# A change to a kernel

A Trainium2 kernel in raw Bass. Each change is traced through the code before it is run; then its result is given, and at the end why.

## The inputs

From the reference program:

~~~python
kernel_name = 'mk_xattn_seq_d1_seqx_r4_59fe81'
~~~

The reference program's inputs, by name, type and shape:

~~~text
x: float32 [2, 1024, 256]
ctx_1024: float32 [2, 77, 256]
L0_xattn_Wq_s: float32 [16, 256, 16]
L0_xattn_bq_s: float32 [16, 16]
L0_xattn_Wk_s: float32 [16, 256, 16]
L0_xattn_bk_s: float32 [16, 16]
L0_xattn_Wv_s: float32 [16, 256, 16]
L0_xattn_bv_s: float32 [16, 16]
L0_xattn_W1: float32 [256, 256]
L0_xattn_b1: float32 [256]
L0_xattn_g1: float32 [256]
L0_xattn_be1: float32 [256]
L0_xattn_Wq_c: float32 [16, 256, 16]
L0_xattn_bq_c: float32 [16, 16]
L0_xattn_Wk_c: float32 [16, 256, 16]
L0_xattn_bk_c: float32 [16, 16]
L0_xattn_Wv_c: float32 [16, 256, 16]
L0_xattn_bv_c: float32 [16, 16]
L0_xattn_W2: float32 [256, 256]
L0_xattn_b2: float32 [256]
L0_xattn_g2: float32 [256]
L0_xattn_be2: float32 [256]
L0_xattn_g3: float32 [256]
L0_xattn_be3: float32 [256]
L0_xattn_Wf1: float32 [256, 1024]
L0_xattn_bf1: float32 [1024]
L0_xattn_Wf2: float32 [1024, 256]
L0_xattn_bf2: float32 [256]
~~~

## The kernel

This version passes the check below. Parts that the changes do not touch are left out, as marked.

~~~python
from contextlib import ExitStack
import concourse.bass as bass
from concourse import mybir
ALU = mybir.AluOpType
ACT = mybir.ActivationFunctionType
AX = mybir.AxisListType
F32 = mybir.dt.float32
F32R = mybir.dt.float32r
BF16 = mybir.dt.bfloat16
P = 128
B, T, C, H, D = 2, 1024, 256, 16, 16
S_CTX = 77
FF = 4 * C
EPS = 1e-5
HI, LO = 0, 1
PASSES = [(HI, HI), (HI, LO), (LO, HI)]
KC = C // P
CHUNK = 512
CT = CHUNK // P
NCH = B * T // CHUNK
TILES = T // P
GH = 4
NG = B * H // GH
GW = GH * D
PARTS = 3
QP = [0, 0, 0, 1, 1, 2]
KP = [0, 1, 2, 0, 1, 0]
ROWS = D * len(QP)
Q_RUNS = [(0, 0, 3), (3, 1, 2), (5, 2, 1)]
K_RUNS = [(0, 0, 3), (3, 0, 2), (5, 0, 1)]
ROWS_S = ROWS + PARTS
SCALE = float(D) ** 0.5
NEG = -1e30
BANK = 512
M_BANKS = 3
S_BANKS = 3
P_SLOTS = 3
BQ_S, BK_S, BQ_C, BK_C, G1, BE1, G2, BE2, G3, BE3, BF1 = 0, 2, 4, 6, 8, 10, 12, 14, 16, 18, 20
NCOLS = 20 + FF // P
BV_S, B1, BV_C, B2, BF2 = range(5)
W1, WQ_C, W2 = 0, C, 2 * C
class Attention:
    def __init__(self, causal, keys, slots, before):
# ... lines 44 to 56 left out
        if causal:
            self.units = [(ui, h, k) for ui, (_, width) in enumerate(self.steps)
                          for h in range(GH) for k in range(-(-width // BANK))]
        else:
            self.units = [(0, h, k) for k in range(T // BANK) for h in range(GH)]
        self.pieces, self.product_at = [], {}
        if causal:
            for ui, (tiles, _) in enumerate(self.steps):
                self.pieces.append((ui, [(n, bank) for n, tile in enumerate(tiles)
                                         for bank in range(tile[1] // BANK, 2)]))
                to = (ui + 1) % self.n_steps
# ... lines 68 to 83 left out
        self.before = before
    def first_unit(self, ui):
        return sum(u[0] < ui for u in self.units)
    def unit_width(self, u):
        ui, _, k = self.units[u]
        return min(BANK, self.steps[ui][1] - k * BANK)
    def units_to(self, g, ui=0):
        return self.unit0 + g * len(self.units) + self.first_unit(ui)
    def pieces_to(self, g, n=0):
        return self.piece0 + g * self.n_pieces + n
    def step_end(self, g, u):
        ui = self.units[u][0]
        return ui if u + 1 == len(self.units) or self.units[u + 1][0] != ui else None
    def probs_slot(self, g, ui):
        return (self.n_steps * g + ui + (not self.causal)) % P_SLOTS
    def slot_free(self, g, ui):
        step = self.n_steps * g + ui - P_SLOTS
        if step >= 0:
            return self.pieces_to(step // self.n_steps, sum(p[0] <= step % self.n_steps for p in self.pieces))
        if not self.before:
            return 0
        b = self.before
        last = max(n for n in range(NG * b.n_steps) if n % P_SLOTS == self.probs_slot(g, ui))
        return b.pieces_to(last // b.n_steps, sum(p[0] <= last % b.n_steps for p in b.pieces))
    def spread(self, costs):
        total, at, out = sum(costs), 0.0, []
        for c in costs:
            out.append(at / total)
            at += c
        return out
    def place(self, events, starts, length, chunk_starts, shifts):
        unit_at = self.spread([self.unit_width(u) + BANK for u in range(len(self.units))])
        chunk_at = self.spread([nh * w + 64 for _, _, nh, _, w in self.chunks])
        for g in range(NG):
            for c in range(len(self.chunks)):
                events.append((chunk_starts[g] + length * chunk_at[c], 0, ("chunk", self, g, c)))
            events.append((shifts[g], 0, ("shift", self, g)))
            for u in range(len(self.units)):
                t = starts[g] + length * unit_at[u]
                events.append((t, 1, ("score", self, g, u)))
                if u in self.product_at:
                    lag, n = self.product_at[u]
                    if g >= lag:
                        events.append((t, 2, ("product", self, g - lag, n)))
SELF = Attention(True, T, slots=(0, 1, 2), before=None)
CROSS = Attention(False, S_CTX, slots=(2, 0, 3, 1, 4), before=SELF)
USES = ("chunk", "shift", "rows", "turn", "qproj")
SELF_US, CROSS_US = 26.0, 6.5
END = NG * SELF_US
SELF_EARLY = [14, 18, 22, 26, 30, 36, 44]
def order():
    events = []
    starts = [g * SELF_US for g in range(NG)]
    SELF.place(events, starts, SELF_US, [t - 1.35 * SELF_US for t in starts], [t - 0.23 * SELF_US for t in starts])
    crossed = [END + CROSS_US * g + (END_GAP if g >= NG // B else 0.0) for g in range(NG)]
    leads = [17.0, 17.0, 15.0, 13.0, 13.0, 14.0, 15.0, 16.0]
    CROSS.place(events, crossed, CROSS_US, [t - a for t, a in zip(crossed, leads)],
                [t - a + CROSS_US + 1.8 for t, a in zip(crossed, leads)])
    def add(t, *what):
        events.append((t, 3, what))
    add(crossed[0] + 0.45 * CROSS_US, "product", SELF, NG - 1, SELF.n_pieces - 1)
    for g in range(NG):
        after = starts[g + 1] if g + 1 < NG else END
        add(after + (5.4 if g + 1 < NG else 3.2), "copy", SELF, g, 0)
        add(after + (5.5 if g + 1 < NG else 4.6), "packed", SELF, g)
        if g % 2:
            at = after + (10.1 if g + 1 < NG else 8.0)
            add(at, "inverted", SELF, g)
            add(at + 0.1, "stored", SELF, g)
            add(at + 0.1, "spread", SELF, g)
            add(at + 8.8, "divided", SELF, g)
    for g in range(NG):
        nxt = crossed[g] + CROSS_US
        add(nxt - 0.07 * CROSS_US, "product", CROSS, g, 0)
        if g + 1 < NG:
            add(nxt + 0.45 * CROSS_US, "product", CROSS, g, 1)
    for g in range(NG - 1):
        nxt = crossed[g] + CROSS_US
        for n in range(2):
            add(nxt + (0.46 + 0.5 * n) * CROSS_US, "copy", CROSS, g, n)
        if g < NG - 2:
            add(nxt + 1.1 * CROSS_US, "packed", CROSS, g)
        if g % 2 and g < NG - 3:
            add(nxt + 1.6 * CROSS_US, "inverted", CROSS, g)
            add(nxt + 1.62 * CROSS_US, "stored", CROSS, g)
            add(nxt + 1.64 * CROSS_US, "spread", CROSS, g)
            add(nxt + 2.9 * CROSS_US, "divided", CROSS, g)
    add(crossed[-1] + CROSS_US, "stored", CROSS, NG - 3)
    add(crossed[-1] + CROSS_US, "spread", CROSS, NG - 3)
    add(crossed[-1] + CROSS_US - 0.2, "inverted", CROSS, NG - 3)
    for n, t in enumerate([5.2 * SELF_US, 5.8 * SELF_US, END + 17.0, END + 20.0]):
        for half in range(2):
            add(t + 1.5 * half, "rows", SELF, n, half)
        add(t + 6.0, "norm", SELF, n)
    for n, t in enumerate([6.25 * SELF_US, 6.6 * SELF_US, END + 24.5, END + 28.0]):
        for kc in range(KC):
            add(t + 0.4 * kc, "turn", SELF, n, kc)
        for hh in range(2):
            add(t + 3.0 + 1.0 * hh, "qproj", SELF, n, hh)
            add(t + 5.0 + 1.0 * hh, "second", SELF, n, hh)
    for n, t in enumerate([END + 9.0, END + 13.0, END + 33.0, END + 37.0]):
        add(t, "bias", SELF, n)
    for g, t in enumerate([7.1 * SELF_US, 7.15 * SELF_US, 7.2 * SELF_US, END + 0.5]):
        add(t, "load", CROSS, g)
    for g in range(NG // B, NG):
        add(END + 35.5 + 0.1 * g, "load", CROSS, g)
    w2 = END + 47.0
    for n in range(2):
        for half in range(2):
            add(w2 + 4.0 * n + 1.5 * half, "rows", CROSS, n, half)
        add(w2 + 8.0 + 4.0 * n, "norm", CROSS, n)
    add(END + 34.5, "raw", SELF, 0)
    events.sort(key=lambda e: e[:2])
    stream = [what for _, _, what in events] + [("product", CROSS, NG - 1, 1)]
    uses = [what for what in stream if what[0] in USES]
    count, kept = 0, []
    for what in stream:
        if what[0] in USES:
            kept.append(("use", what[1], count, what))
            count += 1
        else:
            kept.append(what)
    return kept, uses
END_GAP = 32.0
STREAM, RING = order()
USE_AT = {what: i for i, what in enumerate(RING)}
def dve_uses(use):
    return sum(what[0] != "turn" for what in RING[:use + 1])
ACT_NORMS = [0, 1, 2, 3, 2 * NCH, 2 * NCH + 1]
def at_least(eng, sem, value):
    if not isinstance(value, int) or value > 0:
        eng.wait_ge(sem, value)
def build(nc, x, w_qkv, w_ctx, w_mid, w_f1, w_f2, ctx_t, cols, rows, out):
    x_d = x.rearrange("b t c -> (b t) c").rearrange("(n p) c -> p n c", p=P)
    out_d = out.rearrange("b t c -> (b t) c").rearrange("(n p) c -> p n c", p=P)
    q_dram = nc.dram_tensor("q_parts", (PARTS, NG, GW, T), BF16).ap()
    k_dram = nc.dram_tensor("k_parts", (PARTS, NG, GW, T), BF16).ap()
    qc_dram = nc.dram_tensor("qc_parts", (PARTS, NG, GW, T), BF16).ap()
    recip_dram = nc.dram_tensor("recip_rows", (2, NG // 2, 2 * GH, T), F32).ap()
    kc_dram = nc.dram_tensor("kc_parts", (PARTS, NG, GW, S_CTX), BF16).ap()
    with ExitStack() as ctx:
        def sb(name, shape, dt=F32):
            return ctx.enter_context(nc.sbuf_tensor(name, shape, dt))
        def sem(name):
            return ctx.enter_context(nc.semaphore(name))
        xs = sb("xs", [P, NCH * CT, C])
        wmid = sb("wmid", [P, KC, 3 * C])
        col = sb("col", [P, NCOLS])
        row = sb("row", [P, 5, C])
        identf = sb("identf", [P, P])
        identb = sb("identb", [P, P], BF16)
        maskb = sb("maskb", [P, P], BF16)
        neghalf = sb("neghalf", [P, CT])
        arena_h = sb("arena_h", [P, NG // 2 * T])
        heads_out = arena_h[:, :].rearrange("p (g t) -> p g t", g=NG // 2)
        recips = sb("recips", [P, T])
        sums = sb("sums", [P, 2 * GH * T // P])
# ... lines 241 to 244 left out
        with ExitStack() as self_only:
            arena_v = self_only.enter_context(nc.sbuf_tensor("arena_v", [P, NG * TILES * GW], F32))
# ... lines 247 to 252 left out
        with ExitStack() as between:
            xn_mid = between.enter_context(nc.sbuf_tensor("xn_mid", [P, 2, KC, CHUNK], F32))
# ... lines 255 to 271 left out
        with ExitStack() as attention_only:
            stacks = attention_only.enter_context(nc.sbuf_tensor("stacks", [ROWS_S, 6, GH, T], BF16))
            arena_p = attention_only.enter_context(nc.sbuf_tensor("arena_p", [P, P_SLOTS * GH * T], F32))
# ... lines 275 to 285 left out
        def scratch(*shape):
            n = 1
            for s in shape:
                n *= s
            a = arena_p[:, at[0]:at[0] + n]
            at[0] += n
            names = "abcd"[:len(shape)]
            if len(shape) == 1:
                return a
            return a.rearrange("p (" + " ".join(names) + ") -> p " + " ".join(names),
                               **{k: s for k, s in zip(names, shape)})
        xn_t = scratch(2, KC, CHUNK)
        rest = scratch(4, CHUNK)
        full = rest[:, 0:2, :]
        rest_mid = arena_v[:, 0:4 * CHUNK].rearrange("p (a b) -> p a b", a=4)
        def normed_t(k, kc):
            return xn_mid[:, k % 2, kc, :] if NCH <= k < 2 * NCH else xn_t[:, k % 2, kc, :]
        ps = ctx.enter_context(nc.psum_tensor("ps", [P, 8, 512], F32))
        acc = ps[:, 6:8, :].rearrange("p b (j c) -> p (b j) c", c=C)
        out_region = ps[:, 6:8, :].rearrange("p b n -> p (b n)")
        def m_bank(use):
            return ps[:, S_BANKS + use % M_BANKS, :]
# ... lines 308 to 319 left out
        half_in = sem("half_in")
        parts_out = [sem(f"parts_out{s}") for s in range(4)]
        wf1_halves, wf2_halves = sem("wf1_halves"), sem("wf2_halves")
        wqkv_halves, xn_low_a = sem("wqkv_halves"), sem("xn_low_a")
# ... lines 324 to 342 left out
        scores, exps, pv = sem("scores"), sem("exps"), sem("pv")
# ... lines 344 to 346 left out
        for n in range(NCH):
            if n + 2 < NCH:
                a_order.append(("w", 2 * NCH + n + 2))
            a_order.append(("f", n))
        a_at = {key: i for i, key in enumerate(a_order)}
        U_KC, U_QC, U_H = 4 * NCH, 4 * NCH + 2, 4 * NCH + 2 + 2 * NCH
        def split_unit(u):
            if u < U_KC:
                n, s = divmod(u, 4)
                dst, c0 = (k_dram, BK_S) if s % 2 else (q_dram, BQ_S)
                hh = s // 2
            elif u < U_QC:
                hh = u - U_KC
                d = [kc_dram[:, 4 * b + 2 * hh:4 * b + 2 * hh + 2, :, :] for b in range(B)]
                return B * S_CTX, BK_C + hh, [(a.rearrange("p g r t -> (g r) p t"), b * S_CTX, S_CTX)
                                              for b, a in enumerate(d)]
            else:
                n, hh = divmod(u - U_QC, 2)
                dst, c0 = qc_dram, BQ_C
            b, t0 = n // 2, (n % 2) * CHUNK
            a = dst[:, 4 * b + 2 * hh:4 * b + 2 * hh + 2, :, t0:t0 + CHUNK]
            return CHUNK, c0 + hh, [(a.rearrange("p g r t -> (g r) p t"), 0, CHUNK)]
        def parts_landed(u):
            return 16 * sum(2 if U_KC <= v < U_QC else 1 for v in range(u % 4, u + 1, 4))
        def rest_of(u, width):
            return (rest_mid if u >= U_QC else rest)[:, u % 4, 0:width]
        def qproj_use(u):
            return USE_AT["qproj", SELF, (u - U_QC) // 2, u % 2]
        def split_from(u, width):
            return m_bank(qproj_use(u))[:, 0:width] if u >= U_QC else ps[:, unit_bank(u), 0:width]
        def unit_bank(u):
            if u < U_KC:
                return (2, 6, 7, 2)[u % 4]
            return (2, 6)[u % 2]
        def pack_sums(eng, a, s, g):
            eng.wait_ge(s.out_copied, a.n_copies * (g + 1))
            at_least(eng, s.recips_stored, 16 * (g // 2))
            if a.before and g < 2:
                eng.wait_ge(of[a.before].recips_stored, 16 * (NG // 2))
            r0 = GW * (g % 2)
            eng.dma_start(sums[r0:r0 + GW, :],
                          out_t[1::2 * D, g % 2, :].rearrange("h (s c) -> h s c", c=sums.shape[1]))\
                .then_inc(s.sums_in[g % 2], 16)
        def pack_heads(eng, a, s, g):
            eng.wait_ge(s.out_copied, a.n_copies * (g + 1))
            r0 = GW * (g % 2)
            eng.dma_start(heads_out[r0:r0 + GW, g // 2, :],
                          out_t[0::2, g % 2, :])\
                .then_inc(s.heads_in[g % 2], 16)
        block = ctx.enter_context(nc.Block())
        @block.sync
        def _(sp):
# ... lines 399 to 401 left out
            for n in range(1, NCH):
                sp.dma_start(xs[:, n * CT:(n + 1) * CT, :], x_d[:, n * CT:(n + 1) * CT, :]).then_inc(x_in[n], 16)
                if n == 1:
                    sp.dma_start(row[:, :, :], rows.rearrange("(o r) c -> o r c", o=1).to_broadcast([P, 5, C]))\
                        .then_inc(row_in, 16)
            sp.dma_start(wctx[:, :, :], w_ctx.rearrange("(k p) n -> p k n", p=P)).then_inc(ctx_in, 16)
            sp.dma_start(ctxt[:, :, :], ctx_t.rearrange("(k p) n -> p k n", p=P)).then_inc(ctx_in, 16)
            sp.dma_start(wmid[:, :, :], w_mid.rearrange("(k p) n -> p k n", p=P)).then_inc(mid_in, 16)
            def store_parts(u):
                width, _, dsts = split_unit(u)
                sp.wait_ge(split_p, u + 1)
                for dst, c0, w in dsts:
                    sp.dma_start(dst, parts[:, u % 4, :, c0:c0 + w]).then_inc(parts_out[u % 4], 16)
            def load_blocks(src, dst, which, gs, arrived, lo=0, hi=None, blks=range(len(QP))):
                for blk in blks:
                    r0, n = next((b * D + blk - b, n) for b, _, n in Q_RUNS if b <= blk < b + n)
                    sp.dma_start(dst[r0:r0 + (D - 1) * n + 1:n, :, lo:hi],
                                 src[which[blk], gs, :, lo:hi].rearrange("g (d h) t -> d g h t", d=D))\
                        .then_inc(arrived, 16)
            def load_half(half):
                lo, hi = half * CHUNK, (half + 1) * CHUNK
                arrived = S1.q_in[0] if half else half_in
                for slot in range(2):
                    sp.wait_ge(parts_out[slot], parts_landed(4 * half + slot))
                load_blocks(q_dram, q_stack[:, 0, :, :], QP, slice(0, 1), arrived, lo, hi)
                load_blocks(k_dram, k_self[:, 0, :, :], KP, slice(0, 1), arrived, lo, hi)
            def load_run(src, dst, g, arrived, blk, part, n, same):
                rows_of = src[part:part + (1 if same else n), g, :, :].rearrange("p (d h) t -> d p (h t)", d=D)
                sp.dma_start(dst[blk * D:(blk + n) * D, :, :].rearrange("p h t -> p (h t)"),
                             rows_of.to_broadcast([D, n, GH * T]) if same else rows_of).then_inc(arrived, 16)
            def load_stacks(a, g, runs=range(2 * len(Q_RUNS))):
                s, slot = of[a], a.slots[g % a.nb]
                if a.causal:
                    if g >= a.nb:
                        sp.wait_ge(scores, SELF.units_to(g - a.nb + 1))
                elif g < a.nb:
                    held = max(n for n in range(NG) if n % SELF.nb == slot % SELF.nb)
                    sp.wait_ge(scores, SELF.units_to(held + 1))
                else:
                    sp.wait_ge(scores, CROSS.units_to(g - a.nb + 1))
                for n in runs:
                    if n < len(Q_RUNS):
                        load_run(q_dram if a.causal else qc_dram, q_stack[0:ROWS, slot, :, :], g, s.q_in[g % a.nb],
                                 *Q_RUNS[n], True)
                    elif a.causal:
                        load_run(k_dram, k_self[0:ROWS, slot, :, :], g, s.q_in[g % a.nb],
                                 *K_RUNS[n - len(Q_RUNS)], False)
            def load_shift(a, g, use):
                sp.wait_ge(use_read, dve_uses(use))
                for k in range(PARTS):
                    n = GH * TILES
                    dst = q_stack[ROWS + k:ROWS + k + 1, a.slots[g % a.nb], :, :]
                    sp.dma_start(dst.rearrange("o h (i t) -> o (h i) t", t=P), shift_t[k * n:(k + 1) * n, :])\
                        .then_inc(of[a].shift_in[g % a.nb], 16)
            def store_recips(a, g):
                s = of[a]
                sp.wait_ge(s.recips_done, g // 2 + 1)
                dst = recip_dram[0 if a.causal else 1, g // 2]
                sp.dma_start(dst.rearrange("h (s c) -> (h s) c", c=sums.shape[1]), sums[:, :])\
                    .then_inc(s.recips_stored, 16)
            def spread_recips(a, g):
                s = of[a]
                dst = recip_dram[0 if a.causal else 1, g // 2]
                sp.wait_ge(s.recips_stored, 16 * (g // 2 + 1))
                at_least(sp, s.heads_done, g // 2)
                if a.before and g < 2:
                    sp.wait_ge(of[a.before].heads_done, NG // 2)
                sp.dma_start(recips[:, :], dst.rearrange("h (o t) -> h o t", o=1).to_broadcast([2 * GH, D, T]))\
                    .then_inc(s.recips_in, 16)
            def self_loads(g, u):
                if g == NG - 1 and SELF.step_end(g, u) == 1:
                    sp.wait_ge(S1.v_set, NG)
                    sp.dma_start(wf2, w_f2.rearrange("(k p) n -> p k n", p=P)).then_inc(ff_in, 16)
                if g and u < 2 * len(Q_RUNS):
                    if g - 1 + SELF.nb < NG:
                        load_stacks(SELF, g - 1 + SELF.nb, [u])
                    if g == NG - 2:
                        sp.wait_ge(scores, SELF.units_to(NG - 2))
                        load_blocks(kc_dram, k_ctx.rearrange("p g h t -> p (g h) t"), KP, slice(0, NG), S2.k_in,
                                    blks=[u])
            def attention():
                for op, a, *what in STREAM:
                    if op == "use" and what[1][0] == "shift":
                        load_shift(a, what[1][2], what[0])
                    elif op == "packed":
                        pack_sums(sp, a, of[a], *what)
                        pack_heads(sp, a, of[a], *what)
                    elif op == "stored":
                        store_recips(a, *what)
                    elif op == "spread":
                        spread_recips(a, *what)
                    elif op == "score" and a.causal:
                        self_loads(*what)
                    elif op == "second":
                        store_parts(U_QC + 2 * what[0] + what[1])
                    elif op == "load":
                        wait_parts(U_QC + NCH if what[0] < NG // B else U_H)
                        load_stacks(a, *what)
                    elif op == "raw":
                        sp.wait_ge(split_p, U_H)
                        sp.dma_start(wf1, w_f1.rearrange("(k p) n -> p k n", p=P)).then_inc(ff_in, 16)
                pack_sums(sp, CROSS, S2, NG - 2)
                pack_heads(sp, CROSS, S2, NG - 2)
                pack_heads(sp, CROSS, S2, NG - 1)
                store_recips(CROSS, NG - 1)
                spread_recips(CROSS, NG - 1)
            def wait_parts(units):
                for slot in range(4):
                    sp.wait_ge(parts_out[slot], parts_landed(max(u for u in range(units) if u % 4 == slot)))
            for u in range(U_QC):
                if u in (NCH, 2 * NCH):
                    load_half(u // NCH - 1)
                if u == 3 * NCH:
                    wait_parts(2 * NCH)
                    load_stacks(SELF, 1)
                store_parts(u)
            load_stacks(SELF, 2)
            wait_parts(U_QC)
            attention()
            for n in range(NCH):
                for half in range(2):
                    sp.wait_ge(acc_read, 2 * a_at["f", n] + half + 1)
                    t0 = n * CT + 2 * half
                    sp.dma_start(out_d[:, t0:t0 + 2, :], xs[:, t0:t0 + 2, :]).then_inc(out_done, 16)
            sp.wait_ge(out_done, 16 * 2 * NCH)
        @block.gpsimd
        def _(pool):
            c = [0]
            def made(ins, n=1):
                ins.then_inc(consts, 1)
                c[0] += 1
# ... lines 533 to 557 left out
            def add_bias(k):
                n = k % NCH
                r = (B1, B2, BF2)[k // NCH]
                pool.wait_ge(ln_done, CT * (k + 1))
                if k == 0:
                    pool.wait_ge(row_in, 16)
                for j in range(CT):
                    xt = xs[:, n * CT + j, :]
                    ins = pool.tensor_tensor(xt, xt, row[:, r, :], ALU.add)
                ins.then_inc(bias_added, 1)
            def third_parts(*units):
                for u in units:
                    width, _, _ = split_unit(u)
                    p = parts[:, u % 4, :, 0:width]
                    pool.wait_ge(split_b, u + 1)
                    pool.tensor_tensor(p[:, 2, :], rest_of(u, width), p[:, 1, :], ALU.subtract)\
                        .then_inc(split_p, 1)
            def weight_halves(high, low, w, done):
                pool.tensor_copy(high, w).then_inc(done, 1)
                pool.wait_ge(done, 1)
                pool.tensor_tensor(low, w, high, ALU.subtract).then_inc(done, 1)
            def set_v(g):
                pool.wait_ge(acc_read, 2 * a_at["v", 1 + 2 * (g // (NG // B))] + 2)
                if g > 1:
                    pool.wait_ge(pv, SELF.pieces_to(g - 1))
                pool.tensor_copy(v_group[:, g % 2, :, :, 0::2],
                                 v_self[:, g, :, :].rearrange("p i (h d) -> p i h d", d=D)).then_inc(S1.v_set, 1)
            def set_v_ctx():
                pool.wait_ge(acc_read, 2 * a_at["vc", 0] + 2)
                pool.wait_ge(pv, SELF.pieces_to(NG - 1))
                pool.wait_ge(S1.masked, SELF.kt * (NG - 1) + 1)
                pool.memset(v_group[64:P, 0, :, :, :], 0.0).then_inc(S2.v_set, 1)
                pool.wait_ge(S2.v_set, 1)
                pool.memset(v_group[0:S_CTX, 0, :, :, 1::2], 1.0).then_inc(S2.v_set, 1)
                pool.tensor_copy(v_group[0:S_CTX, 0, :, :, 0::2],
                                 v_ctx[:, :, :].rearrange("p g (h d) -> p g h d", d=D)).then_inc(S2.v_set, 1)
# ... lines 594 to 607 left out
            def mask(g, ui):
                pool.wait_ge(exps, SELF.units_to(g, ui + 1))
                for i, q0, w, off in SELF.steps[ui][0]:
                    blk = probs[:, SELF.probs_slot(g, ui), :, off:off + P]
                    pool.affine_select(out=blk, in_=blk, compare_op=ALU.is_ge, fill=0.0, base=0,
                                       pattern=[[0, GH], [1, P]], channel_multiplier=-1).then_inc(S1.masked, 1)
            def attention():
                set_v(0)
                for op, a, *what in STREAM:
                    if op == "use" and what[1][0] == "chunk" and what[1][3] + 1 == len(a.chunks):
                        split_shift(a, what[1][2])
                        if not a.causal and what[1][2] == NG - 1:
                            pool.wait_ge(ff_in, 32)
                            weight_halves(*wf1r, wf1, wf1_halves)
                    elif op == "norm":
                        ln_root((NCH if a.causal else 2 * NCH) + what[0])
                    elif op == "bias":
                        add_bias(NCH + what[0])
                    elif op == "second":
                        third_parts(U_QC + 2 * what[0] + what[1])
                    elif op == "score" and a.causal and a.step_end(*what) is not None:
                        mask(what[0], a.step_end(*what))
                        if a.step_end(*what) == 0:
# ... lines 631 to 635 left out
            def low_half(k):
                for kc in range(KC):
                    pool.wait_ge(tp_read, 2 * k + kc + 1)
                    pool.tensor_tensor(xn_r[:, LO, k % 2, kc, :], xn_t[:, k % 2, kc, :], xn_r[:, HI, k % 2, kc, :],
                                       ALU.subtract).then_inc(xn_low_a, 1)
# ... lines 641 to 657 left out
            pool.wait_ge(consts, 9)
            third_parts(*range(12, U_QC))
            pool.wait_ge(acc_full, 2 * a_at["v", NCH - 1] + 2)
            pool.wait_ge(split_p, U_QC)
            made(pool.memset(probs[64:P, 2, :, SELF.steps[2][1]:T], 0.0))
            pool.wait_ge(consts, 10)
# ... lines 664 to 673 left out
        def _(act):
            def copy_half(k, kc, bank):
# ... lines 676 to 682 left out
                if kc == 0 and 2 * NCH + 2 <= k:
                    act.wait_ge(ring_full, U_QC + 8 * (k - 2 * NCH - 2) + 8)
                    act.wait_ge(xn_low, KC * (k - 2 * NCH - 1))
                if kc == 0 and 2 <= k < NCH:
# ... lines 687 to 694 left out
            def copy_norm(k):
                for kc in range(KC):
                    copy_half(k, kc, ps[:, kc, :])
            def first_part(u):
                width, c, _ = split_unit(u)
                if u < U_QC:
                    act.wait_ge(ring_full, u + 1)
                else:
                    act.wait_ge(use_full, dve_uses(qproj_use(u)))
                if u >= 4:
                    act.wait_ge(parts_out[u % 4], parts_landed(u - 4))
                nc.scalar.activation(parts[:, u % 4, 0, 0:width], split_from(u, width), ACT.Identity,
                                     bias=col[:, c:c + 1]).then_inc(split_a, 1)
            def second_part(u):
                width, _, _ = split_unit(u)
                if u < U_QC:
                    act.wait_ge(split_v, u + 1)
                else:
                    act.wait_ge(use_read, dve_uses(qproj_use(u)))
                nc.scalar.activation(parts[:, u % 4, 1, 0:width], rest_of(u, width), ACT.Copy)\
                    .then_inc(split_b, 1)
            def split(units):
                first_part(units[0])
                for u, after in zip(units, units[1:]):
                    first_part(after)
                    second_part(u)
                second_part(units[-1])
            def exp(a, g, u):
                ui, h, k = a.units[u]
                unit, width = a.units_to(g) + u, a.unit_width(u)
                if u == 0 or a.units[u - 1][0] != ui:
                    at_least(act, pv, a.slot_free(g, ui))
                act.wait_ge(scores, unit + 1)
                nc.scalar.activation(probs[0:a.kp, a.probs_slot(g, ui), h, k * BANK:k * BANK + width],
                                     ps[0:a.kp, unit % S_BANKS, 0:width], ACT.Exp, scale=SCALE).then_inc(exps, 1)
            def copy_out(a, g, n):
                s = of[a]
                act.wait_ge(pv, a.pieces_to(g, (n + 1) * a.n_pieces // a.n_copies))
                if n == 0:
                    at_least(act, s.sums_in[g % 2], 16 * (g // 2))
                    at_least(act, s.heads_in[g % 2], 16 * (g // 2))
                    if a.before and g < 2:
                        act.wait_ge(of[a.before].sums_in[g], 16 * (NG // 2))
                        act.wait_ge(of[a.before].heads_in[g], 16 * (NG // 2))
                w = T // a.n_copies
                nc.scalar.activation(out_t[:, g % 2, n * w:(n + 1) * w], out_region[:, n * w:(n + 1) * w],
                                     ACT.Copy).then_inc(s.out_copied, 1)
# ... lines 742 to 759 left out
            def apply_norm(k):
                p = k % 2
                act.wait_ge(ln_rstd, k + 1)
                if k >= 2:
                    act.wait_ge(tp_full, 2 * (k - 2) + 2)
                for j in range(CT):
                    nc.scalar.activation(xn[:, p, j, :], xs[:, k % NCH * CT + j, :], ACT.Identity,
                                         scale=rstd[:, p, j:j + 1], bias=neg_mean[:, p, j:j + 1]).then_inc(ln_done, 1)
# ... lines 768 to 779 left out
            split(range(4 * (NCH - 1), U_QC))
            act.wait_ge(split_p, U_QC)
            act.wait_ge(acc_full, 2 * a_at["vc", 0] + 2)
            act.wait_ge(tp_full, 2 * NCH)
            attention()
            apply_norm(2 * NCH + 1)
            def hidden(n):
                if n:
                    act.wait_ge(acc_full, 2 * a_at["f", n - 1] + 2)
                for f in range(FF // P):
                    u = U_H + n * (FF // P) + f
                    act.wait_ge(ring_full, u + 1 - 2 * NCH)
                    nc.scalar.activation(hid_r[:, HI, f, :], ps[:, 2 + u % 4, :], ACT.Relu,
                                         bias=col[:, BF1 + f:BF1 + f + 1]).then_inc(hid_full, 1)
                    at_least(act, hid_low, u - U_H - 1)
                    nc.scalar.activation(full[:, u % 2, :], ps[:, 2 + u % 4, :], ACT.Relu,
                                         bias=col[:, BF1 + f:BF1 + f + 1]).then_inc(hid_done, 1)
# ... lines 797 to 801 left out
        def _(pe):
            def turn_norm(k):
                i, p = k, k % 2
                pe.wait_ge(ln_done, CT * (k + 1))
                for kc in range(KC):
                    at_least(pe, tp_read, 2 * (i - 1) + kc + 1)
                    for j in range(CT):
                        ins = nc.tensor.transpose(ps[:, kc, j * P:(j + 1) * P], xn[:, p, j, kc * P:(kc + 1) * P],
                                                  identf[:, :])
                    ins.then_inc(tp_full, 1)
            def ring_free(u):
# ... lines 813 to 823 left out
                elif u - 4 >= U_H:
                    pe.wait_ge(hid_done, u - 4 - U_H + 1)
            def project(u, k, weights, rhs, width, n_terms=KC):
                ring_free(u)
                for t in range(n_terms):
                    ins = nc.tensor.matmul(ps[:, unit_bank(u), 0:width], weights(t), rhs(t),
                                           start=(t == 0), stop=(t == n_terms - 1))
                ins.then_inc(ring_full, 1)
            def rows_product(key, lhs_t, rhs, n_k):
                i = a_at[key]
                for half in range(2):
                    at_least(pe, acc_read, 2 * (i - 1) + half + 1)
                    if key[0] == "v":
                        pe.wait_ge(split_v, 4 * key[1] + 2 + half)
                    for j in (2 * half, 2 * half + 1):
                        for k in range(n_k):
                            ins = nc.tensor.matmul(acc[:, j, :], lhs_t(k, j), rhs(k), start=(k == 0),
                                                   stop=(k == n_k - 1))
                    ins.then_inc(acc_full, 1)
# ... lines 843 to 858 left out
            def context():
# ... lines 860 to 864 left out
                pe.wait_ge(acc_read, 2 * i)
                pe.wait_ge(split_v, U_QC)
                for b in range(B):
                    for kc in range(KC):
# ... lines 869 to 871 left out
            def k_rows(a, n, g, h, lo):
                at = (g * GH + h) * S_CTX
                return k_self[0:n, a.slots[g % a.nb], h, lo:lo + P] if a.causal else k_ctx_row[0:n, at:at + P]
# ... lines 875 to 897 left out
            def shift_rows(use, a, g):
                pe.wait_ge(shift_step, 5 * (a.group0 + g + 1))
                dst = m_bank(use).bitcast(BF16)[0:PARTS * GH * TILES, 0:P]
                return nc.tensor.transpose(dst, shift[:, :, :].rearrange("p a b -> p (a b)"), identb[:, :])
            def rows(use, a, n, half):
                b, t0 = n // 2, n % 2 * CHUNK + 2 * half * P
                pe.wait_ge(of[a].heads_done, KC * (b + 1))
                if a.causal and n == 0:
                    pe.wait_ge(mid_in, 16)
                w0 = W1 if a.causal else W2
                for j in range(2):
                    for kc in range(KC):
                        ins = nc.tensor.matmul(m_bank(use)[:, j * C:(j + 1) * C],
                                               heads_out[:, KC * b + kc, t0 + j * P:t0 + (j + 1) * P],
                                               wmid[:, kc, w0:w0 + C], start=(kc == 0), stop=(kc == KC - 1))
                return ins
            def turn(use, n, kc):
                pe.wait_ge(ln_done, CT * (NCH + n + 1))
                for j in range(CT):
                    ins = nc.tensor.transpose(m_bank(use)[:, j * P:(j + 1) * P],
                                              xn[:, n % 2, j, kc * P:(kc + 1) * P], identf[:, :])
                return ins
            def qproj(use, n, hh):
                pe.wait_ge(tp_read, 2 * (NCH + n) + 2)
                for kc in range(KC):
                    ins = nc.tensor.matmul(m_bank(use), wmid[:, kc, WQ_C + hh * P:WQ_C + (hh + 1) * P],
                                           normed_t(NCH + n, kc), start=(kc == 0), stop=(kc == KC - 1))
                return ins
# ... lines 926 to 966 left out
            def bank_free(use):
                if use < M_BANKS:
                    return
                held = RING[use - M_BANKS]
                if held[0] == "turn":
                    pe.wait_ge(tp_read, 2 * (NCH + held[2]) + held[3] + 1)
                else:
                    pe.wait_ge(use_read, dve_uses(use - M_BANKS))
            def attention(lo, hi=None):
                for op, a, *what in STREAM[lo:hi]:
# ... lines 977 to 980 left out
                    elif op == "use":
# ... lines 982 to 987 left out
                        elif kind == "rows":
                            rows(use, a, *which).then_inc(use_full, 1)
                        elif kind == "turn":
                            turn(use, *which).then_inc(tp_full, 1)
# ... lines 992 to 1002 left out
            attention(SELF_EARLY[5], SELF_EARLY[6])
            pe.wait_ge(split_v, U_QC)
            pe.wait_ge(acc_read, 2 * a_at["vc", 0] + 2)
            pe.wait_ge(consts, 9)
            attention(SELF_EARLY[6], -1)
            pe.wait_ge(exps, CROSS.units_to(NG))
            def heads_product(k, s, w0):
                b, t0 = k % NCH // 2, k % 2 * CHUNK
                pe.wait_ge(s.heads_done, KC * (b + 1))
                rows_product(("w", k), lambda kc, j: heads_out[:, KC * b + kc, t0 + j * P:t0 + (j + 1) * P],
                             lambda kc: wmid[:, kc, w0:w0 + C], KC)
# ... lines 1014 to 1017 left out
            def feed_out(n):
                pe.wait_ge(hid_low, (FF // P) * (n + 1))
                if n == 0:
                    pe.wait_ge(wf2_halves, 2)
                    pe.wait_ge(S2.out_copied, CROSS.n_copies * NG)
                terms = [(k, hw, hx) for k in range(FF // P) for hx, hw in PASSES]
                rows_product(("f", n), lambda t, j: hid_r[:, terms[t][2], terms[t][0], j * P:(j + 1) * P],
                             lambda t: wf2r[:, terms[t][1], terms[t][0], :], len(terms))
            def hidden(n):
                k = 2 * NCH + n
                pe.wait_ge(xn_low, KC * (n + 1))
                for f in range(FF // P):
                    u = U_H + n * (FF // P) + f
                    ring_free(u)
                    terms = [(kc, hw, hx) for kc in range(KC) for hw, hx in PASSES]
                    for i, (kc, hw, hx) in enumerate(terms):
                        ins = nc.tensor.matmul(ps[:, 2 + u % 4, :], wf1r[hw][:, kc, f * P:(f + 1) * P],
                                               xn_r[:, hx, k % 2, kc, :], start=(i == 0),
                                               stop=(i == len(terms) - 1))
                    ins.then_inc(ring_full, 1)
# ... lines 1038 to 1045 left out
        def _(dve):
            def ln_sums(k):
                n, p = k % NCH, k % 2
                at_least(dve, ln_var, k)
                at_least(dve, ln_done, CT * (k - 1))
                for j in range(CT):
                    nc.vector.bn_stats(stats[:, j, :], xs[:, n * CT + j, :]).then_inc(ln_stats, 1)
                dve.wait_ge(ln_stats, CT * (k + 1))
                for j in range(CT):
                    ins = nc.vector.bn_aggr(mean_var[:, p, j, :], stats[:, j, :])
                ins.then_inc(ln_var, 1)
            def ln_apply(k):
                n, p = k % NCH, k % 2
                dve.wait_ge(ln_rstd, k + 1)
                if 2 <= k < NCH or NCH + 2 <= k < 2 * NCH or 2 * NCH + 2 <= k:
                    dve.wait_ge(tp_full, 2 * (k - 2) + 2)
                for j in range(CT):
                    nc.vector.tensor_scalar(xn[:, p, j, :], xs[:, n * CT + j, :], mean_var[:, p, j, 0:1],
                                            rstd[:, p, j:j + 1], ALU.subtract, ALU.mult).then_inc(ln_done, 1)
            def split(u):
                width, c, _ = split_unit(u)
                dve.wait_ge(split_a, u + 1)
                at_least(dve, split_p, u - 3)
                nc.vector.scalar_tensor_tensor(rest_of(u, width), split_from(u, width), col[:, c:c + 1],
                                               parts[:, u % 4, 0, 0:width], ALU.add, ALU.subtract)\
                    .then_inc(split_v if u < U_QC else use_read, 1)
            def add_v(n):
                b, i0 = n // 2, (n % 2) * CT
                for half in range(2):
                    dve.wait_ge(acc_full, 2 * a_at["v", n] + half + 1)
                    for j in (2 * half, 2 * half + 1):
                        dst = v_self[:, 4 * b:4 * b + 4, i0 + j, :]
                        ins = nc.vector.tensor_tensor(dst, acc[:, j, :].rearrange("p (g c) -> p g c", g=4),
                                                      row[:, BV_S, :].rearrange("p (g c) -> p g c", g=4), ALU.add)
                    ins.then_inc(acc_read, 1)
            def add_half(bank, n, half):
                xt = xs[:, n * CT + 2 * half:n * CT + 2 * half + 2, :]
                return nc.vector.tensor_tensor(xt, bank, xt, ALU.add)
            def add_rows(key, n, bias_k):
                i = a_at[key]
                dve.wait_ge(bias_added, bias_k + 1)
                for half in range(2):
                    dve.wait_ge(acc_full, 2 * i + half + 1)
                    add_half(acc[:, 2 * half:2 * half + 2, :], n, half).then_inc(acc_read, 1)
                dve.wait_ge(acc_read, 2 * i + 2)
            def chunk(use, a, g, c):
# ... lines 1092 to 1104 left out
            def shift_rows(use, a, g):
                if a.group0 + g:
                    b, h = (a, g - 1) if g else (a.before, NG - 1)
                    dve.wait_ge(of[b].shift_in[h % b.nb], 16 * PARTS * (h // b.nb + 1))
                src = m_bank(use).bitcast(BF16)[0:PARTS * GH * TILES, 0:P]
                nc.vector.tensor_copy(shift_t[:, :], src).then_inc(use_read, 1)
            def rows(use, a, n, half):
                norm = (NCH if a.causal else 2 * NCH) + n
                dve.wait_ge(bias_added, norm - NCH + 1)
                add_half(m_bank(use).rearrange("p (j c) -> p j c", c=C), n, half).then_inc(use_read, 1)
                if half:
                    dve.wait_ge(use_read, dve_uses(use))
                    ln_sums(norm)
            def invert_sums(a, g):
                for p in range(2):
                    dve.wait_ge(of[a].sums_in[p], 16 * (g // 2 + 1))
                nc.vector.reciprocal(sums[:, :], sums[:, :]).then_inc(of[a].recips_done, 1)
            def divide_heads(a, g):
                dve.wait_ge(of[a].recips_in, 16 * (g // 2 + 1))
                for p in range(2):
                    dve.wait_ge(of[a].heads_in[p], 16 * (g // 2 + 1))
                o = heads_out[:, g // 2, :]
                nc.vector.tensor_tensor(o, o, recips[:, :], ALU.mult).then_inc(of[a].heads_done, 1)
            def attention(lo, hi=None):
                for op, a, *what in STREAM[lo:hi]:
                    if op == "inverted":
                        invert_sums(a, *what)
                    elif op == "divided":
                        divide_heads(a, *what)
                    elif op == "norm" and a.causal:
                        ln_apply(NCH + what[0])
                    elif op == "use" and what[1][0] != "turn":
                        use, (kind, _, *which) = what
                        if kind == "qproj":
                            split(U_QC + 2 * which[0] + which[1])
                            continue
                        dve.wait_ge(use_full, dve_uses(use))
# ... lines 1142 to 1145 left out
                        else:
                            rows(use, a, *which)
            for n in range(3):
                dve.wait_ge(x_in[n], 16)
# ... lines 1150 to 1158 left out
                for u in range(4):
                    split(4 * n + u)
                add_v(n)
                if n == 0:
                    dve.wait_ge(x_in[3], 16)
                    ln_sums(3)
            attention(SELF.late_chunk, SELF_EARLY[0])
            for u in range(4):
                attention(SELF_EARLY[u], SELF_EARLY[u + 1])
                split(4 * (NCH - 1) + u)
            add_v(NCH - 1)
            attention(SELF_EARLY[4], SELF_EARLY[5])
            for u in range(2):
                split(U_KC + u)
            for b in range(B):
                dve.wait_ge(acc_full, 2 * a_at["vc", 0] + b + 1)
                nc.vector.tensor_tensor(v_ctx[:, 4 * b:4 * b + 4, :],
                                        acc[0:S_CTX, 2 * b, :].rearrange("p (g c) -> p g c", g=4),
                                        row[0:S_CTX, BV_C, :].rearrange("p (g c) -> p g c", g=4), ALU.add)\
                    .then_inc(acc_read, 1)
            attention(SELF_EARLY[5])
            def xn_low_half(n):
                k = 2 * NCH + n
                for kc in range(KC):
                    dve.wait_ge(tp_read, 2 * k + kc + 1)
                    nc.vector.tensor_tensor(xn_r[:, LO, k % 2, kc, :], xn_t[:, k % 2, kc, :],
                                            xn_r[:, HI, k % 2, kc, :], ALU.subtract).then_inc(xn_low, 1)
            def hidden_low_halves(n, fs):
                for f in fs:
                    u = n * (FF // P) + f
                    dve.wait_ge(hid_done, u + 1)
                    nc.vector.tensor_tensor(hid_r[:, LO, f, :], full[:, (U_H + u) % 2, :], hid_r[:, HI, f, :],
                                            ALU.subtract).then_inc(hid_low, 1)
            divide_heads(CROSS, NG - 3)
            invert_sums(CROSS, NG - 1)
            xn_low_half(0)
            for n in range(NCH):
                if n == 0:
                    hidden_low_halves(n, range(FF // P))
                    divide_heads(CROSS, NG - 1)
                elif n + 1 < NCH:
                    hidden_low_halves(n, range(0, 4))
                    ln_apply(2 * NCH + n + 1)
                    hidden_low_halves(n, range(4, FF // P))
                else:
                    hidden_low_halves(n, range(FF // P))
                if n + 1 < NCH:
                    xn_low_half(n + 1)
                if n + 2 < NCH:
                    add_rows(("w", 2 * NCH + n + 2), n + 2, NCH + n + 2)
                    ln_sums(2 * NCH + n + 2)
                add_rows(("f", n), n, 2 * NCH + n)
def kernel(x, ctx_1024, **w):
    import numpy as np
    import concourse.bacc as bacc
    from concourse.bass_utils import run_bass_kernel_spmd as run
    w = {k.removeprefix("L0_xattn_"): np.asarray(v) for k, v in w.items()}
    def flat(name):
        return w[name].transpose(1, 0, 2).reshape(C, H * D)
    def by_channel(a):
        return a.reshape(-1, NG // B, GH, D).transpose(0, 1, 3, 2).reshape(a.shape[0], H * D)
    def channel_cols(v):
        return v.reshape(-1, P).T
    arrays = {
        "x": np.asarray(x),
        "w_qkv": np.concatenate([by_channel(flat("Wq_s")), by_channel(flat("Wk_s")), flat("Wv_s")], 1),
        "w_ctx": np.concatenate([by_channel(flat("Wk_c")), flat("Wv_c")], 1),
        "w_mid": np.concatenate([w["W1"], by_channel(flat("Wq_c")), w["W2"]], 1),
        "w_f1": w["Wf1"],
        "w_f2": w["Wf2"],
        "ctx_t": np.asarray(ctx_1024).reshape(B * S_CTX, C).T,
        "cols": np.concatenate([channel_cols(by_channel(w[k].reshape(1, H * D)))
                                for k in ("bq_s", "bk_s", "bq_c", "bk_c")]
                               + [channel_cols(w[k]) for k in
                                  ("g1", "be1", "g2", "be2", "g3", "be3", "bf1")], 1),
        "rows": np.stack([w[k].reshape(C) for k in ("bv_s", "b1", "bv_c", "b2", "bf2")]),
    }
    arrays = {k: np.ascontiguousarray(v) for k, v in arrays.items()}
    nc = bacc.Bacc("TRN2", target_bir_lowering=False, num_devices=1)
    args = [nc.dram_tensor(f"in_{k}", v.shape, mybir.dt.from_np(v.dtype), kind="ExternalInput").ap()
            for k, v in arrays.items()]
    out = nc.dram_tensor("out", (B, T, C), F32, kind="ExternalOutput").ap()
# ... lines 1241 to 1244 left out
~~~

## The check

Each version is built for the chip and then run in the instruction-level simulator with its race detector on. The run must end, and the outputs must be finite and agree with the reference within bounds. A version can fail by a data race, a semaphore race, a deadlock, NaN or inf, wrong values, a read of memory that it has not written, or a refusal by the build. The simulator fills memory that was never written with NaN and refuses most reads of bytes that still belong to an earlier tile.

## Change 1, to the kernel above

~~~diff
--- before.py
+++ after.py
@@ -135,7 +135,7 @@
     events = []
     starts = [g * SELF_US for g in range(NG)]
     SELF.place(events, starts, SELF_US, [t - 1.35 * SELF_US for t in starts], [t - 0.23 * SELF_US for t in starts])
-    crossed = [END + CROSS_US * g + (END_GAP if g >= NG // B else 0.0) for g in range(NG)]
+    crossed = [END + t for t in (0.0, 6.5, 13.5, 20.1, 58.0, 64.5, 71.0, 77.5)]
     leads = [17.0, 17.0, 15.0, 13.0, 13.0, 14.0, 15.0, 16.0]
     CROSS.place(events, crossed, CROSS_US, [t - a for t, a in zip(crossed, leads)],
                 [t - a + CROSS_US + 1.8 for t, a in zip(crossed, leads)])
@@ -163,36 +163,40 @@
             add(nxt + (0.46 + 0.5 * n) * CROSS_US, "copy", CROSS, g, n)
         if g < NG - 2:
             add(nxt + 1.1 * CROSS_US, "packed", CROSS, g)
-        if g % 2 and g < NG - 3:
+        if g == 1:
             add(nxt + 1.6 * CROSS_US, "inverted", CROSS, g)
             add(nxt + 1.62 * CROSS_US, "stored", CROSS, g)
             add(nxt + 1.64 * CROSS_US, "spread", CROSS, g)
             add(nxt + 2.9 * CROSS_US, "divided", CROSS, g)
+    add(END + 51.9, "inverted", CROSS, 3)
+    add(END + 52.0, "stored", CROSS, 3)
+    add(END + 56.0, "spread", CROSS, 3)
+    add(END + 63.0, "divided", CROSS, 3)
     add(crossed[-1] + CROSS_US, "stored", CROSS, NG - 3)
     add(crossed[-1] + CROSS_US, "spread", CROSS, NG - 3)
     add(crossed[-1] + CROSS_US - 0.2, "inverted", CROSS, NG - 3)
-    for n, t in enumerate([5.2 * SELF_US, 5.8 * SELF_US, END + 17.0, END + 20.0]):
+    for n, t in enumerate([5.2 * SELF_US, 5.8 * SELF_US, END + 17.0, END + 17.1]):
         for half in range(2):
-            add(t + 1.5 * half, "rows", SELF, n, half)
-        add(t + 6.0, "norm", SELF, n)
-    for n, t in enumerate([6.25 * SELF_US, 6.6 * SELF_US, END + 24.5, END + 28.0]):
+            add(t + (1.5 if n < 2 else 0.05) * half, "rows", SELF, n, half)
+        add((t + 6.0, t + 6.0, END + 18.0, END + 19.0)[n], "norm", SELF, n)
+    for n, t in enumerate([6.25 * SELF_US, 6.6 * SELF_US, END + 21.0, END + 23.0]):
         for kc in range(KC):
             add(t + 0.4 * kc, "turn", SELF, n, kc)
         for hh in range(2):
             add(t + 3.0 + 1.0 * hh, "qproj", SELF, n, hh)
             add(t + 5.0 + 1.0 * hh, "second", SELF, n, hh)
-    for n, t in enumerate([END + 9.0, END + 13.0, END + 33.0, END + 37.0]):
+    for n, t in enumerate([END + 9.0, END + 13.0, END + 72.0, END + 72.5]):
         add(t, "bias", SELF, n)
     for g, t in enumerate([7.1 * SELF_US, 7.15 * SELF_US, 7.2 * SELF_US, END + 0.5]):
         add(t, "load", CROSS, g)
-    for g in range(NG // B, NG):
-        add(END + 35.5 + 0.1 * g, "load", CROSS, g)
-    w2 = END + 47.0
+    for g, t in zip(range(NG // B, NG), (31.5, 31.6, 53.5, 56.5)):
+        add(END + t, "load", CROSS, g)
+    w2 = END + 66.0
     for n in range(2):
         for half in range(2):
             add(w2 + 4.0 * n + 1.5 * half, "rows", CROSS, n, half)
         add(w2 + 8.0 + 4.0 * n, "norm", CROSS, n)
-    add(END + 34.5, "raw", SELF, 0)
+    add(END + 59.0, "raw", SELF, 0)
     events.sort(key=lambda e: e[:2])
     stream = [what for _, _, what in events] + [("product", CROSS, NG - 1, 1)]
     uses = [what for what in stream if what[0] in USES]
@@ -204,7 +208,6 @@
         else:
             kept.append(what)
     return kept, uses
-END_GAP = 32.0
 STREAM, RING = order()
 USE_AT = {what: i for i, what in enumerate(RING)}
 def dve_uses(use):
@@ -495,7 +498,12 @@
                     elif op == "second":
                         store_parts(U_QC + 2 * what[0] + what[1])
                     elif op == "load":
-                        wait_parts(U_QC + NCH if what[0] < NG // B else U_H)
+                        if what[0] < NG // B:
+                            wait_parts(U_QC + NCH)
+                        else:
+                            for n in range(NCH // 2, NCH):
+                                u = U_QC + 2 * n + what[0] % (NG // B) // 2
+                                sp.wait_ge(parts_out[u % 4], parts_landed(u))
                         load_stacks(a, *what)
                     elif op == "raw":
                         sp.wait_ge(split_p, U_H)
@@ -1189,9 +1197,9 @@
                     dve.wait_ge(hid_done, u + 1)
                     nc.vector.tensor_tensor(hid_r[:, LO, f, :], full[:, (U_H + u) % 2, :], hid_r[:, HI, f, :],
                                             ALU.subtract).then_inc(hid_low, 1)
+            xn_low_half(0)
             divide_heads(CROSS, NG - 3)
             invert_sums(CROSS, NG - 1)
-            xn_low_half(0)
             for n in range(NCH):
                 if n == 0:
                     hidden_low_halves(n, range(FF // P))
~~~

### Trace

1. The hunks, in order.
 - `crossed`: second-half values stay 58, 64.5, 71, 77.5 after END (the old 6.5·g + 32). Groups 2 and 3 move to 13.5 and 20.1, shifting their score, chunk, shift, product and copy events.
 - CROSS 3's "inverted", "stored", "spread", "divided" become 51.9, 52, 56, 63 (`sums`, `recips`, `recip_dram`, `heads_out[:,1]`).
 - SELF rows 2 and 3 at 17.0–17.15, norms at 18 and 19, turns at 21 and 23, qproj and second following (ring banks 3–5, `xn`, `xn_mid`, `parts`).
 - SELF biases 2 and 3 at 72 and 72.5 (`xs`, `bias_added`). CROSS loads 4–7 at 31.5, 31.6, 53.5, 56.5 (`q_stack`). `w2` to 66, "raw" to 59 (`wf1`, `ff_in`).
 - `END_GAP` removed. The load's wait is narrowed (`parts_out`). `xn_low_half(0)` moves ahead of `divide_heads(CROSS, NG - 3)`.

2. `END_GAP`: its only printed use was in the replaced `crossed` line. `SELF_EARLY` indexes the first 44 stream entries, far before END, and no moved event lands there.

3. Because every engine walks one STREAM, a deadlock needs a wait whose producer is missing or stands later in the stream or in a tail. For groups 2 and 3: product(2,0) 19.545 and product(2,1) 22.925 follow copies (1,0) 15.99 and (1,1) 19.24. copy(2,0) is 22.99 and copy(2,1) 26.24; product(3,0) is 26.145, product(3,1) 29.525. Thus bank 6's and bank 7's copies each precede the next matching product, assuming the pieces map that way; `product` itself is left out. packed(2) at 27.15 needs `out_copied` 6, the last being copy(2,1) at 26.24, and `recips_stored` 16, stored(1) at 23.53. packed(3) at 33.75 follows copy(3,1) at 32.84. Chunk 3 starts at 7.1 after its load at 0.5; shift 3 at 15.4 precedes its score at 20.1. No producer is late.

4. Are the CROSS 3 divisions too late for the buffers? inverted(3) waits for `sums_in` 32 on both parities, from packed(2) and packed(3). Stored at 52 waits `recips_done` 2. Spread at 56 waits `recips_stored` 32 and `heads_done` 1; divided(1) is at 13 + 18.85 = 31.85. divided(3) at 63 waits `recips_in` 32. `pack_sums` for g=4, at 71.65, waits `recips_stored` 32, so it cannot overwrite `sums` before the store lands. CROSS rows at 66 wait `heads_done` 2, supplied at 63. spread(5) at 84 also waits `heads_done` 2. All are met earlier in stream order.

5. SELF rows 2 and 3: the self division of g=7 is at 16.8, ahead of 17.0, so `heads_done` 4 is met. The second half of rows 3 runs `ln_sums(7)`, which waits `ln_var` 7 (given by `ln_sums(6)` at 17.05) and `ln_done` 24, meaning norm 5, long finished. `ln_apply(6)` at 18 uses `mean_var` parity 0, which `ln_sums(7)` does not write. In the old order rows 3 also came before norm 2.

6. Norm 3 at 19 now precedes turn 2 at 21. `ln_apply(7)` writes `xn[:, 1]` and waits `tp_full` 12, the transposes of k=5; turn 2 reads `xn[:, 0]`. Distinct halves.

7. Both turn-3 uses now precede qproj 2. The sequence is rows ×4, turn2 ×2, turn3 ×2, qproj2 ×2, qproj3 ×2. turn3-0 takes the bank of rows3-1 and waits `use_read`; turn3-1 takes turn2-0's and waits `tp_read` 13; qproj2-0 takes turn2-1's and needs `tp_read` 14. ACT copies in the same order. Could the copy of k=7 overwrite `xn_mid` half 1 while qproj 1 reads it? `copy_half` is partly left out, but turn 3's `tp_full` comes after qproj 1 on TensorE, where the Trainium skill states that matmuls start and complete in program order. Half 0, read by qproj 2, is not touched by k=7.

8. Units 22 to 25: qproj(2,*) at 24, 25; second(2,*) at 26, 27; qproj(3,*) at 26, 27; second(3,*) at 28, 29. Units 22, 23, 24, 25 use `parts` slots 2, 3, 0, 1. `split` waits `split_p` u−3, for u=25 that is 22, unit 21's, from batch 0. At the equal time 26 the stable sort puts second(2,0) first; neither order creates a cycle.

9. The narrowed wait: `u = U_QC + 2 * n + what[0] % (NG // B) // 2` with U_QC 18. Groups 4 and 5 give hh 0, units 22 and 24; groups 6 and 7 give units 23 and 25. `split_unit` writes groups `4*b + 2*hh` and the next, for t0 = 0 and 512, so those two units are exactly the data loaded. Does a shared semaphore let a wait pass early? Each unit is the last on its slot, and `parts_landed(u)` is that slot's full total, so the wait means everything landed, as the Trainium skill requires of a DMA completion count. Stores are issued at 26–29, before 31.5.

10. Slot reuse: load 4 takes slot 4 and waits SELF units through group 7. Load 5 takes slot 2 and waits CROSS `units_to(1)`; load 6 slot 0, `units_to(2)`; load 7 slot 3, `units_to(3)`. All scores finish in stream before 27. Chunks 4–7 start at 45, 50.5, 56, 61.5, after 31.5, 31.6, 53.5, 56.5. Shifts at 53.3, 58.8, 64.3, 69.8 also follow their loads.

11. Later biases: CROSS rows 0 and 1 need `bias_added` 5 and 6, from 9 and 13. Biases 6 and 7 wait `ln_done` 28 and 32. Could ACT's norm 8 falsely supply 32? It waits `ln_rstd` 9, which GpSimd makes at 74, after bias 7. No. The tail's `add_rows` for chunks 2 and 3 needs counts 7 and 8, supplied inside the stream.

12. "raw" at 59: its `split_p` 26 is complete by 29. GpSimd waits `ff_in` 32 at the last chunk of group 7, at or after 61.5, so the DMA is issued earlier. Nothing before it on SP waits for later GpSimd work.

13. The tail swap: `xn_low_half(0)` waits `tp_read` 17 and 18. These need ACT's copies of k=8, TensorE's transposes, and ACT's norm 8. Could any of these need `divide_heads(CROSS, 5)`? Printed readers of the third and fourth `heads_done` counts are `heads_product` for batch 1 and the tail spread. `hidden(0)` on TensorE waits `xn_low`, not these. TensorE's final loop is left out; no printed dependency closes a cycle. Its `xn_r` placement is left out too; the ACT copy into the HI half already stands before the read.

14. No fault was found. The riskiest access is the `qc_dram` load for groups 4 to 7, closed by `sp.wait_ge(parts_out[u % 4], parts_landed(u))`; the remaining doubt is the tail swap with hidden lines. The forecast is that the run ends with correct values.

Verdict before the run: it passes the check (chance of passing: 84 in 100).

### Result

The version passed the check. It also gave the right result on a Trainium2 chip.

## Why change 1 passed

A near version failed with a data race:

~~~text
PsumBankConflict: PSUM bank conflict (core 0): PE WRITE(ps) and the earlier Activation READ(ps) both use PSUM bank 0, partitions 0-31, and nothing orders them: the earlier instruction is Activation instruction #469 and engine PE is only synchronized with Activation instructions through #468.
Prior Instruction I-2038 : ACT Activation wait:S[scores]>=376 out=[dt.float32@arena_p_set+3584:[[12288, 77], [1, 512]]] in=[dt.float32@ps_set:[[4096, 77], [1, 512]], 0, 4, 0] func=ActivationFunctionType.Exp  update:S[exps]++1
[cut]
~~~

From that version to this one:

~~~diff
--- before.py
+++ after.py
@@ -136,5 +136,5 @@
     starts = [g * SELF_US for g in range(NG)]
     SELF.place(events, starts, SELF_US, [t - 1.35 * SELF_US for t in starts], [t - 0.23 * SELF_US for t in starts])
-    crossed = [END + t for t in (0.0, 6.5, 13.5, 18.5, 58.0, 64.5, 71.0, 77.5)]
+    crossed = [END + t for t in (0.0, 6.5, 13.5, 20.1, 58.0, 64.5, 71.0, 77.5)]
     leads = [17.0, 17.0, 15.0, 13.0, 13.0, 14.0, 15.0, 16.0]
     CROSS.place(events, crossed, CROSS_US, [t - a for t, a in zip(crossed, leads)],
~~~

The place that could break is the order of score units where two cross groups meet. `place` spreads a group's eight units over `CROSS_US`, so group 2, starting at 13.5, puts its last unit at 13.5 + 6.5·7/8 = 19.1875. Banks go by `unit % S_BANKS`, and `.then_inc(exps, 1)` counts completions without naming the unit. From this code the rule follows: the count identifies a unit only if the stream keeps unit order.

In the near version group 3 started at 18.5, ahead of 19.1875. The blamed exp waits for `scores` 376, so it is unit 375. It covers 77 partitions and writes offset 3584, which is slot 0, h=3, k=1: the last unit of cross group 2. Unit 376 thus ran before 375. A count of 376 then covered units 0–374 and 376, not 375. PE reused bank 0 on that count, likely for unit 378. `score` is left out, but this fits the message: PE synchronized through #468, while the read is #469.

The value 20.1 in `crossed` lies after 19.1875 and restores the order. The Trainium skill states that PE and ACT meeting in one bank and quadrant is a hardware collision. The near version was not run on a chip.

The trace in hindsight. The forecast was right, but the decisive risk was never tested: no step compares the last score of one cross group with the first of the next. Step 3 takes group 3's 20.1 only against products, copies, loads and shifts, and step 10 only says that scores end before 27. The missing comparison is 19.1875 against 20.1. Steps 3, 7 and 13 rested partly on left-out lines (`product`, `copy_half`, TensorE's final loop). The pass settles their doubts for this version: the copies, the `xn_mid` reuse and the moved `xn_low_half(0)` neither raced nor deadlocked in the simulator, and the chip gave the right result.

To carry over. When start times of groups that share a rotating bank and one completion counter are moved, compute the last unit's time of each group and check that it precedes the next group's first, because the count stands for a unit only in unit order.
